# Two graph attention layers over listed neighbours with gathered rows

A Trainium2 kernel in Tile, and a series of changes to it. Each change is traced through the code, then its result is given.

The kernel builds a neighbour list for each node from `adj`, sorts the nodes by list length, and runs two attention layers over units of up to four groups of 32 nodes. In each layer `gathers` fills rows of a ring in SBUF by indirect DMA from the `pool` queue, `dve` forms the scores, `act` takes the exponential, and `pe` sums the weighted rows into the PSUM tile `po`. The result `y` is transposed through `ps_t` tiles, multiplied by a weight matrix into `ps_m` tiles, normalised and scattered out. The `InOrder` wrappers keep the wrapped instructions of each engine in the order of the code, while Tile adds the semaphores and gives tiles their slots. Within a layer `gathers` refills a ring row only after its index is in `self.free`, which happens once both half products that read it have been issued.

## The inputs

The reference program's inputs, by name, type and shape:

~~~text
x: float32 [2708, 1024]
adj: int32 [2708, 2708]
L0_gnn_Wf: float32 [1024, 1024]
L0_gnn_bf: float32 [1024]
L0_gnn_Wg: float32 [1024, 1024]
L0_gnn_bg: float32 [1024]
L0_gnn_W: float32 [1024, 1024]
L0_gnn_bW: float32 [1024]
L1_gnn_W: float32 [1024, 1024]
L1_gnn_a1: float32 [1024, 1]
L1_gnn_a2: float32 [1024, 1]
~~~

## The kernel

This version passes the check below. Parts that the changes do not touch are left out, as marked.

~~~python
from contextlib import ExitStack
import concourse.bass as bass
import concourse.tile as tile
from concourse import mybir
from concourse.masks import make_identity
from concourse._compat import with_exitstack
F32 = mybir.dt.float32
BF16 = mybir.dt.bfloat16
I32 = mybir.dt.int32
AF = mybir.ActivationFunctionType
ALU = mybir.AluOpType
AX = mybir.AxisListType
NEG = -9000000000000000.0
BIG = 3.4028234663852886e38
SLOPE = 0.2
EPS = 1e-5
def split_nodes(n):
    if n % 128 == 0:
        return [128] * (n // 128)
    nb = n // 128 + 1
    for k in range(nb):
        last = n - 128 * (nb - 1 - k) - 112 * k
        if 96 < last <= 128:
            return [128] * (nb - 1 - k) + [112] * k + [last]
    raise ValueError(n)
CAP = 40
NONE = 8192
SORTED = [10] + [7] * 4 + [6] * 13 + [5] * 30 + [4] * 28 + [3] * 9
BLOCKS = [
# ... lines 30 to 38 left out
GROUPS = [84]
# ... lines 40 to 42 left out
TILES = [SORTED[_g] for _g in GROUPS]
class InOrder:
    def __init__(self, tc, engine):
        self.tc, self.engine, self.last = tc, engine, None
    def __getattr__(self, name):
        op = getattr(self.engine, name)
        def run(*args, **kwargs):
            made = self.tc.keep_in_program_order(op(*args, **kwargs))
            if self.last is not None:
                self.tc.add_manual_dep(
                    made.ins, self.last,
                    mybir.DependencyInfo(mybir.DependencyClass.NoSync, mybir.DependencyReason.DATA),
                    reason="in order")
            self.last = made.ins.name
            return made
        return run
@with_exitstack
def tile_two_graph_attention_layers(
# ... lines 61 to 80 left out
def listed_path(ctx, tc, x, adj, Wf, bf, Wg, bg, W, bW, W1, a1, a2, out):
    nc = tc.nc
    P = 128
    N, D = x.shape
    KC = D // P
    H = D // 512
    TW = D + 16
    NB = (N + P - 1) // P
    nsize = [min(P, N - P * b) for b in range(NB)]
    NG = (N + 31) // 32
    nrows = [32] + [P] * (NB - 1)
    valid = [N - 32 * (NG - 1)] + [P] * (NB - 1)
    start = [0] + [valid[0] + P * b for b in range(NB - 1)]
    groups = [[0]] + [list(range(g, g + 4)) for g in range(1, NG, 4)]
    QT = CAP // 4
    Q = 4
    assert len(TILES) == NG == 4 * NB - 3 and max(TILES) <= QT
    R0, R1 = 20, 32
    covers = lambda r: next(g for g in range(1, NG + 1, 4) if sum(TILES[:g]) >= r)
    NSL0 = covers(R1)
    pe, dve, act, pool, sp = (InOrder(tc, e) for e in (nc.tensor, nc.vector, nc.scalar, nc.gpsimd, nc.sync))
    const = ctx.enter_context(tc.tile_pool(name="const", bufs=1))
    small = ctx.enter_context(tc.tile_pool(name="small", bufs=3))
    dram = ctx.enter_context(tc.tile_pool(name="dram", bufs=1, space=bass.MemoryType.DRAM))
    ps_t = ctx.enter_context(tc.tile_pool(name="ps_t", bufs=2, space=bass.MemoryType.PSUM))
    ps_m = ctx.enter_context(tc.tile_pool(name="ps_m", bufs=2, space=bass.MemoryType.PSUM))
    ps_s = ctx.enter_context(tc.tile_pool(name="ps_s", bufs=1, space=bass.MemoryType.PSUM))
    LD = dram.tile([N * Q, QT], I32, name="LD")
    T1 = dram.tile([N, TW], F32, name="T1")
    X1S = dram.tile([N, D], F32, name="X1S")
    ident = const.tile([P, P], F32, name="ident")
    make_identity(nc, ident)
    misc = const.tile([P, 8], F32, name="misc")
    ones, s0, bad = misc[:, 0:1], misc[:, 1:2], misc[:, 4:8]
    nc.gpsimd.memset(ones, 1.0)
    ones3 = const.tile([35, P], BF16, name="ones3")
    nc.gpsimd.memset(ones3, 1.0)
    stack = const.tile([P, 32], F32, name="stack")
    rep = const.tile([P, Q, 32], F32, name="rep")
    quad = const.tile([P, Q], F32, name="quad")
    nc.gpsimd.memset(quad, 0.0)
    for q in range(Q):
        rows = slice(32 * q, 32 * q + 32)
        nc.gpsimd.tensor_copy(stack[rows], ident[rows, rows])
        nc.gpsimd.memset(quad[rows, q:q + 1], 1.0)
    for q in range(Q):
        nc.gpsimd.tensor_copy(rep[:, q, :], stack)
    rep = rep.rearrange("p q i -> p (q i)")
    SL = const.tile([P, NG, QT], I32, name="SL")
    SL0 = const.tile([P, NSL0, QT], I32, name="SL0")
    ids = const.tile([P, NB], I32, name="ids")
    nc.gpsimd.memset(ids[:, 0:1], 0)
    idq = const.tile([P, NG], I32, name="idq")
    flag = const.tile([1, 1], I32, name="flag")
    f1 = const.tile([P, NB], F32, name="f1")
    nc.gpsimd.memset(f1, 0.0)
    rows3 = const.tile([35, D], BF16, name="rows3")
    c3, b3 = rows3[0:3], rows3[32:35]
    scores = [const.tile([P, Q, QT], F32, name=f"scores{i}") for i in range(2)]
    for t in scores:
        nc.gpsimd.memset(t, 0.0)
    def gather(engine, dst, table, idx, rows=N):
        engine.indirect_dma_start(
            out=dst, out_offset=None, in_=table,
            in_offset=bass.IndirectOffsetOnAxis(ap=idx, axis=0), bounds_check=rows - 1, oob_is_err=False)
    wm = ctx.enter_context(tc.tile_pool(name="wm", bufs=1))
    M = wm.tile([P, KC, D], F32, name="M")
    rb = wm.tile([P, D], F32, name="rb")
    u1b = wm.tile([P, D], F32, name="u1b")
    u2b = wm.tile([P, D], F32, name="u2b")
    NSEG, SEG = 20, 136
    NCL = QT + 1
    with tc.tile_pool(name="pre", bufs=1) as pre:
        iota = pre.tile([P, N], F32, name="iota")
        nc.gpsimd.iota(iota, pattern=[[-1, N]], base=NONE, channel_multiplier=0,
                       allow_small_or_imprecise_dtypes=True)
        L = pre.tile([P, NB, CAP], F32, name="L")
        PL = pre.tile([P, NB, Q, QT], I32, name="PL")
        tot = pre.tile([P, NB], F32, name="tot")
        cnt = pre.tile([P, NB], F32, name="cnt")
        cls = pre.tile([P, NB], F32, name="cls")
# ... lines 162 to 164 left out
        none = pre.tile([P, 1], F32, name="none")
        nc.gpsimd.memset(none, float(NONE))
        def ramp(name, count, step, base, dtype=F32, part=0):
            t = pre.tile([P, count], dtype, name=name)
            nc.gpsimd.iota(t, pattern=[[step, count]], base=base, channel_multiplier=part,
                           allow_small_or_imprecise_dtypes=True)
            return t
        fours = ramp("fours", QT, 4, 0)
        classes = ramp("classes", NCL, 1, 0)
        lows = ramp("lows", 32, 1, 0)
        highs = pre.tile([P, NG], F32, name="highs")
        rows512 = ramp("rows512", NB, 512, 0)
        part4 = ramp("part4", 1, 0, 0, part=4)
        lower = pre.tile([P, P], BF16, name="lower")
# ... lines 179 to 181 left out
        early = pre.tile([P, NB, NB], F32, name="early")
# ... lines 183 to 185 left out
        onesb = pre.tile([P, P], BF16, name="onesb")
        nc.gpsimd.memset(onesb, 1.0)
        qcol = pre.tile([P, 1], F32, name="qcol")
# ... lines 189 to 203 left out
        with tc.tile_pool(name="adjp", bufs=3) as adjp, tc.tile_pool(name="cands", bufs=2) as cands, \
                tc.tile_pool(name="wt", bufs=1) as wt, tc.tile_pool(name="stage", bufs=3) as stage:
            def row_parts(rest, dst):
                for i in range(3):
                    t = pre.tile([1, 512], BF16, name="part", bufs=2)
                    nc.gpsimd.tensor_copy(t, rest)
                    nc.gpsimd.dma_start(dst[i:i + 1], t)
                    if i < 2:
                        nxt = pre.tile([1, 512], F32, name="rest", bufs=3)
                        nc.gpsimd.tensor_tensor(nxt, rest, t, op=ALU.subtract)
                        rest = nxt
            WfT = wt.tile([P, KC, D], F32, name="WfT")
            half_tile = lambda: wt.tile([P, KC, 512], F32, name="halfT", bufs=2)
# ... lines 217 to 221 left out
            def load_weights(upto):
                while len(loaded) < min(upto, len(order)):
                    w, k = order[len(loaded)]
                    t = stage.tile([P, D], F32, name="rows")
                    act.dma_start(t, w[k * P:(k + 1) * P, :])
                    loaded.append(t)
            at = iter(range(len(order)))
            def turned(dst):
                n = next(at)
                load_weights(n + 3)
                t = loaded[n]
                for k0 in range(0, KC, 4):
                    pt = ps_t.tile([P, 4, P], F32, name="pt")
                    for i in range(4):
                        pe.transpose(pt[:, i, :], t[:, (k0 + i) * P:(k0 + i + 1) * P], ident)
                    act.copy(dst[:, k0:k0 + 4, :], pt)
            def weights():
                late = []
                def flush():
                    while late:
                        late.pop(0)()
                def m_product(k, h):
                    pm = ps_m.tile([P, H, 512], F32, name="pm")
                    for i in range(KC):
                        pe.matmul(pm[:, 0, :], WfT[:, i, k * P:(k + 1) * P], WgT[h][:, i, :],
                                  start=(i == 0), stop=(i == KC - 1))
                    late.append(lambda: act.copy(M[:, k, h * 512:(h + 1) * 512], pm[:, 0, :]))
                def c_product(h):
                    half = slice(h * 512, (h + 1) * 512)
                    pm = ps_m.tile([P, H, 512], F32, name="pm")
# ... lines 252 to 256 left out
                    def take():
                        crow = pre.tile([1, 512], F32, name="rest", bufs=3)
                        act.copy(crow, pm[0:1, 0, :])
                        act.copy(rb[64:128, half], pm[64:128, 0, :])
                        for q in range(2):
                            act.copy(rb[32 * q:32 * q + 32, half], pm[64 + 32 * q:96 + 32 * q, 0, :])
                        row_parts(crow, c3[:, half])
                    late.append(take)
                def u_product(h, wT):
                    half = slice(h * 512, (h + 1) * 512)
                    pm = ps_m.tile([P, H, 512], F32, name="pm")
# ... lines 268 to 271 left out
                    def take():
                        for j, u in enumerate((u1b, u2b)):
                            mine, other = 64 * j, 64 - 64 * j
                            act.copy(u[mine:mine + 64, half], pm[mine:mine + 64, 0, :])
                            for q in (0, 32):
                                act.copy(u[other + q:other + q + 32, half], pm[mine + q:mine + q + 32, 0, :])
                    late.append(take)
                four = pre.tile([32, P], F32, name="four")
                for i, v in enumerate((bg, bf, a1, a2)):
                    act.dma_start(four[8 * i:8 * i + 8], v.rearrange("(k p) -> k p" if i < 2 else "(k p) o -> k (p o)", p=P))
                cols = pre.tile([P, 4, KC], F32, name="cols")
# ... lines 283 to 286 left out
                pt = ps_t.tile([P, 4, P], F32, name="pt")
# ... lines 288 to 291 left out
                for k in range(KC):
# ... lines 293 to 297 left out
                    if k in (2, 5):
                        half = slice(k // 3 * 512, k // 3 * 512 + 512)
                        brow = pre.tile([1, 512], F32, name="rest", bufs=3)
# ... lines 301 to 305 left out
                t = pre.tile([P, KC], F32, name="bfbg")
                t1 = pre.tile([P, 1], F32, name="bfbg1")
                nc.vector.scalar_tensor_tensor(t, bfc, 1.0, bgc, op0=ALU.mult, op1=ALU.mult, accum_out=t1)
                pt = ps_t.tile([P, 4, P], F32, name="pt")
# ... lines 310 to 333 left out
            def lists(b):
                n = nsize[b]
                t = adjp.tile([P, N], I32, name="adj")
# ... lines 337 to 341 left out
                cand = cands.tile([P, NSEG, 8], F32, name="cand")
# ... lines 343 to 350 left out
                j2 = cands.tile([P, CAP], F32, name="j2")
                nc.vector.tensor_scalar(j2[:n], L[:n, b, :], 0.0, 0.0, op0=ALU.is_gt, op1=ALU.add,
                                        accum_out=cnt[:n, b:b + 1])
                j3 = cands.tile([P, QT], F32, name="j3")
                nc.vector.tensor_scalar(j3[:n], fours[:n], cnt[:n, b:b + 1], 0.0, op0=ALU.is_lt, op1=ALU.add,
                                        accum_out=cls[:n, b:b + 1])
            def keep_lists(b):
                n = nsize[b]
                act.activation(PL[:n, b], L[:n, b].rearrange("p (t q) -> p q t", q=Q), AF.Relu,
                                     scale=-1.0, bias=none[:n])
                act.dma_start(LD.rearrange("(n q) t -> n (q t)", q=Q)[b * P:b * P + n, :],
                                    PL[:n, b].rearrange("p q t -> p (q t)"))
# ... lines 363 to 376 left out
        eq = pre.tile([P, NB, NCL], F32, name="eq")
        gt = pre.tile([P, NB, NCL], F32, name="gt")
        nc.vector.tensor_tensor(eq, bc(cls, 2, [P, NB, NCL]), bc(classes, 1, [P, NB, NCL]), op=ALU.is_equal)
        nc.vector.tensor_tensor(gt, bc(cls, 2, [P, NB, NCL]), bc(classes, 1, [P, NB, NCL]), op=ALU.is_gt)
        sumb = pre.tile([P, 2, NCL], BF16, name="sumb")
# ... lines 382 to 384 left out
        pt = ps_t.tile([P, 4, P], F32, name="pt")
        pe.matmul(pt[:, 0, :NCL], lower, sumb[:, 0, :], start=True, stop=False)
        pe.matmul(pt[:, 0, :NCL], onesb, sumb[:, 1, :], start=False, stop=True)
        same = pre.tile([P, NB, NB], F32, name="same")
        nc.vector.tensor_tensor(same, bc(cls, 2, [P, NB, NB]), bc(cls, 1, [P, NB, NB]), op=ALU.is_equal)
        nc.vector.tensor_mul(same, same, early)
        rank = pre.tile([P, 2, NB], F32, name="rank")
# ... lines 392 to 394 left out
        ranki = pre.tile([P, NB], I32, name="ranki")
        nc.vector.tensor_add(ranki, rank[:, 0, :], rank[:, 1, :])
        hl = pre.tile([P, 2, NB], I32, name="hl")
        nc.vector.tensor_scalar(hl[:, 0, :], ranki, 5, None, op0=ALU.logical_shift_right)
        nc.vector.tensor_scalar(hl[:, 1, :], ranki, 31, None, op0=ALU.bitwise_and)
        hlf = pre.tile([P, 2, NB], F32, name="hlf")
        nc.vector.tensor_copy(hlf, hl)
        low = pre.tile([P, NB, 32], F32, name="low")
        nc.vector.tensor_tensor(low, bc(hlf[:, 1, :], 2, [P, NB, 32]), bc(lows, 1, [P, NB, 32]), op=ALU.is_equal)
        low4 = pre.tile([P, NB, 2, 32], BF16, name="low4")
        act.activation(low4[:, :, 0, :], low, AF.Copy, scale=part4)
        nc.vector.tensor_tensor(low4[:, :, 1, :], low, bc(rows512, 2, [P, NB, 32]), op=ALU.mult)
        hot = pre.tile([P, NB, NG], BF16, name="hot")
# ... lines 408 to 411 left out
        pt = ps_t.tile([P, 4, P], F32, name="pt")
# ... lines 413 to 416 left out
        at64 = pre.tile([64, NG], F32, name="at64")
        nc.vector.tensor_copy(at64, pt[:64, 0, :NG])
        pt = ps_t.tile([P, 4, P], F32, name="pt")
# ... lines 420 to 426 left out
        t = pre.tile([P, NB], F32, name="badt")
        nc.vector.scalar_tensor_tensor(t, tot, 1.0, cnt, op0=ALU.mult, op1=ALU.not_equal, accum_out=bad[:, 1:2])
        t = pre.tile([P, NB], F32, name="badu")
        nc.vector.tensor_scalar(t, cnt, 0.0, 0.0, op0=ALU.is_equal, op1=ALU.add, accum_out=bad[:, 2:3])
        t = pre.tile([P, NB], F32, name="badv")
        nc.vector.tensor_scalar(t, L[:, :, 0], float(NONE), 0.0, op0=ALU.is_gt, op1=ALU.add,
                                accum_out=bad[:, 3:4])
    def turn(rows, n, dst, halves=False):
        pts = []
        for k0 in range(0, KC, 4):
            pt = ps_t.tile([P, 4, P], F32, name="pt")
            at = slice(64, 64 + n) if halves and k0 and n < P else slice(0, n)
            for k in range(4):
                pe.transpose(pt[:, k, :n], rows[at, (k0 + k) * P:(k0 + k + 1) * P], ident[at, at])
            pts.append(pt)
        yield
        for k0, pt in zip(range(0, KC, 4), pts):
            if halves and k0 and n == P:
                for a, b in ((0, 64), (64, 0)):
                    act.copy(dst[:, k0:k0 + 4, a:a + 64], pt[:, :, b:b + 64])
            else:
                act.copy(dst[:, k0:k0 + 4, :n], pt[:, :, :n])
    def product(n, xT, w, row=None):
        pm = ps_m.tile([P, H, 512], F32, name="pm")
        for h in range(H):
            half_product(pm, h, n, xT, w, row)
        return pm
    def half_product(pm, h, n, xT, w, row=None):
        c = slice(h * 512, (h + 1) * 512)
        if row is not None:
            pe.matmul(pm[:n, h, :], ones3[row:row + 3, :n], rows3[row:row + 3, c], start=True, stop=False)
        for k in range(KC):
            pe.matmul(pm[:n, h, :], xT[:, k, :n], w[:, k, c],
                      start=(row is None and k == 0), stop=(k == KC - 1))
    def two_products(n, xT, w, row=None):
        halves = [ps_m.tile([P, H, 512], F32, name="pm") for h in range(H)]
        for h in range(H):
            half_product(halves[h], h, n, xT, w, row)
        return halves
    def split_product(xT, w, parts, row=None, pm=None):
        pm = ps_m.tile([P, H, 512], F32, name="pm") if pm is None else pm
        for h in range(H):
            c = slice(h * 512, (h + 1) * 512)
            if row is not None:
                pe.matmul(pm[:32, h, :], ones3[row:row + 3, :32], rows3[row:row + 3, c], start=True, stop=False)
            for k in range(KC // Q):
                for p in range(Q):
                    i = p * KC // Q + k
                    pe.matmul(pm[32 * p:32 * p + 32, h, :], xT[:, i, :32], w[:, i, c],
                              start=(k == 0 and (row is None or p > 0)), stop=(k + 1 == KC // Q))
        yield
        act.copy(parts, flat(pm))
        yield
        pm = ps_m.tile([P, H, 512], F32, name="pm")
        for h in range(H):
            pe.matmul(pm[:, h, :], rep, parts[:, h * 512:(h + 1) * 512], start=True, stop=True)
        return pm
    def whole(steps):
        while True:
            try:
                next(steps)
            except StopIteration as end:
                return end.value
    flat = lambda pm: pm.rearrange("p h d -> p (h d)")
    def scatter(table, idx, src):
        pool.indirect_dma_start(
            out=table, out_offset=bass.IndirectOffsetOnAxis(ap=idx, axis=0), in_=src,
            in_offset=None, bounds_check=N - 1, oob_is_err=False)
    def norm(z, n, made=None):
        st = small.tile([P, H, 6], F32, name="bst")
        mv = small.tile([P, 2], F32, name="mv")
# ... lines 498 to 502 left out
        var, r, t = (small.tile([P, 1], F32, name=s) for s in ("var", "rstd", "newton"))
        dve.tensor_scalar(var[:n], mv[:n, 1:2], EPS, None, op0=ALU.add)
        ri, ti = r.bitcast(I32), t.bitcast(I32)
        dve.tensor_scalar(ti[:n], var.bitcast(I32)[:n], 1, None, op0=ALU.logical_shift_right)
        dve.tensor_scalar(ri[:n], ti[:n], -1.0, float(0x5F3759DF), op0=ALU.mult, op1=ALU.add)
        for _ in range(3):
            dve.tensor_scalar(t[:n], var[:n], r[:n], r[:n], op0=ALU.mult, op1=ALU.mult)
            dve.tensor_scalar(t[:n], t[:n], -0.5, 1.5, op0=ALU.mult, op1=ALU.add)
            dve.tensor_scalar(r[:n], r[:n], t[:n], None, op0=ALU.mult)
        sh = small.tile([P, 1], F32, name="sh")
# ... lines 513 to 515 left out
    MOST = max(sum(TILES[g] for g in gs) for gs in groups)
    class Unit:
        pass
    def cut(most, turns, order):
        units, at = [], 0
        for i, b in enumerate(order):
            u = Unit()
            u.b, u.gs, u.at = b, groups[b], at
            u.G, u.T, u.n = len(u.gs), max(TILES[g] for g in u.gs), nrows[b]
            u.tiles = [(k, g, t) for k, g in enumerate(u.gs) for t in range(TILES[g])]
            u.col = {(k, t): m for m, (k, g, t) in enumerate(u.tiles)}
            u.tiles.sort(key=lambda m: (m[0] // turns, m[2]))
            u.sc = scores[i % 2][:, :u.G, :u.T]
            assert len(u.tiles) <= min(most, MOST)
            at += len(u.tiles)
            units.append(u)
        return units
    class Layer:
        def __init__(self, units, rings, width, table, stp):
            self.units, self.table, self.width, self.stp = units, table, width, stp
            self.first = {g: i for i, g in enumerate(g for u in units for g in u.gs)}
            self.slots = [(t, i) for t in rings for i in range(t.shape[1])]
            self.count = len(self.slots)
            self.order = [(u, g, t) for u in units for _, g, t in u.tiles]
            assert all(self.first[g] < NSL0 for _, g, _ in self.order[:self.count])
            self.next, self.free, self.most = 0, set(), len(self.order)
        def rows(self, m):
            t, k = self.slots[m % self.count]
            return t[:, k, :self.width]
        def gathers(self):
            while self.next < min(self.most, len(self.order)) and (self.next < self.count or self.next - self.count in self.free):
                u, g, t = self.order[self.next]
                idx = SL[:, g, t:t + 1] if self.next >= self.count else SL0[:, self.first[g], t:t + 1]
                gather(pool, self.rows(self.next), self.table, idx)
                self.next += 1
        def soft(self, u):
            sc, shape = u.sc, [P, u.G, u.T]
            mq = small.tile([P, Q], F32, name="mq")
            dve.tensor_reduce(mq[:, :u.G], sc, AX.X, ALU.max)
            m4 = small.tile([32, Q, Q], F32, name="m4")
            for q in range(Q):
                dve.tensor_copy(m4[:, :u.G, q], mq[32 * q:32 * q + 32, :u.G])
            m1 = small.tile([32, Q], F32, name="m1")
            dve.tensor_reduce(m1[:, :u.G], m4[:, :u.G, :], AX.X, ALU.max)
            for q in range(Q):
                dve.tensor_copy(mq[32 * q:32 * q + 32, :u.G], m1[:, :u.G])
            dve.tensor_tensor(sc, sc, mq[:, :u.G].unsqueeze(2).to_broadcast(shape), op=ALU.subtract)
            act.activation(sc, sc, AF.Exp)
            u.st = self.stp.tile([P, MOST, 32], F32, name="st")
            k = 0
            while k < u.G:
                n, t = 1, TILES[u.gs[k]]
                while k + n < u.G and TILES[u.gs[k + n]] == t:
                    n += 1
                c, some = u.col[k, 0], [P, n, t, 32]
                dve.tensor_tensor(u.st[:, c:c + n * t, :].rearrange("p (g t) i -> p g t i", g=n),
                                  sc[:, k:k + n, :t].unsqueeze(3).to_broadcast(some),
                                  stack.unsqueeze(1).unsqueeze(1).to_broadcast(some), op=ALU.mult)
                k += n
            u.rs = small.tile([P, Q], F32, name="rs")
            dve.tensor_reduce(u.rs[:, :u.G], sc, AX.X, ALU.add)
        def sums(self, u, po, hooks, y):
            pt = ps_t.tile([P, 4, P], F32, name="pt")
            place = lambda k, h: 32 * ((k + 2 * h) % 4)
            for h in range(H):
                for k in range(u.G):
                    j = place(k, h)
                    pe.matmul(pt[j:j + 32, 0, h:h + 1], stack, u.rs[:, k:k + 1], start=True, stop=True)
            ri = small.tile([P, H], F32, name="ri")
            spans = [(slice(0, P), slice(0, H))] if u.G == 4 else \
                [(slice(j, j + 32), slice(h, h + 1)) for h in range(H) for j in (place(0, h),)]
            for rows, h in spans:
                dve.reciprocal(ri[rows, h], pt[rows, 0, h])
            index = {(k, t): m for m, (k, g, t) in enumerate(u.tiles)}
            queues = []
            for c in range(4):
                two = [(k, h) for h, k in enumerate((c, (c + 2) % 4)) if k < u.G]
                queues.append([(k, h, t) for t in range(u.T) for k, h in two if t < TILES[u.gs[k]]])
            done, halves = 0, {}
            while any(queues):
                now = [q.pop(0) for q in queues if q]
                for k, h, t in now:
                    j = place(k, h)
                    pe.matmul(po[j:j + 32, h, :], u.st[:, u.col[k, t], :],
                              self.rows(u.at + index[k, t])[:, h * 512:(h + 1) * 512],
                              start=(t == 0), stop=(t == TILES[u.gs[k]] - 1))
                for k, h, t in now:
                    halves[k, t] = halves.get((k, t), 0) + 1
                    if halves[k, t] == H:
                        self.free.add(u.at + index[k, t])
                        self.gathers()
                        for f in hooks.get(done, []):
                            f()
                        done += 1
            for k, fs in sorted(hooks.items()):
                if k >= done:
                    for f in fs:
                        f()
            for h in range(H):
                rows = slice(0, P) if u.G == 4 else slice(place(0, h), place(0, h) + 32)
                c = slice(h * 512, (h + 1) * 512)
                act.activation(y[rows, c], po[rows, h, :], AF.Copy, scale=ri[rows, h:h + 1])
    def masked(u):
        o = small.tile([P, Q, QT], F32, name="off")[:, :u.G, :u.T]
        dve.tensor_scalar(o, SL[:, u.gs[0]:u.gs[0] + u.G, :u.T], float(N), -1e30, op0=ALU.is_ge, op1=ALU.mult)
        return o
    def load_lists(b):
        for g in groups[b]:
            gather(pool, SL[:, g, :], LD[:, :], idq[:, g:g + 1], N * Q)
    def spread(v, n, name):
        qd = small.tile([P, Q], F32, name=name)
        dve.tensor_scalar(qd[:n], quad[:n], v, None, op0=ALU.mult)
        return qd
    ring = ctx.enter_context(tc.tile_pool(name="ring", bufs=1)).tile([P, R0, TW], F32, name="ring")
    with ExitStack() as s0s:
        new_pool = lambda name, bufs: s0s.enter_context(tc.tile_pool(name=name, bufs=bufs))
        Wt = new_pool("w0", 1).tile([P, KC, D], F32, name="Wt")
        tp, frp = new_pool("tp", 2), new_pool("frp", Q)
        stp, xp, yp, jp = (new_pool(n, 1) for n in ("stp0", "xp", "yp", "jp0"))
        zs = new_pool("zp", 1).tile([P, TW], F32, name="z")
        seq = [1, 0, *range(2, NB)]
        units = cut(R0, 2, seq)
        lay = Layer(units, [ring], D, x, stp)
        xb, q, qd, F, Fr, xTs, yTs, Wp, y, Z = ({} for _ in range(10))
        def load_x(b):
            xb[b] = xp.tile([P, D], F32, name="xb") if b > 0 else zs[:, :D]
            gather(pool, xb[b][:nrows[b]], x, ids[:nrows[b], b:b + 1])
        def dot(a, v, n, col):
            j = jp.tile([P, D], BF16, name="j")
            dve.scalar_tensor_tensor(j[:n], a, 1.0, v[:n], op0=ALU.mult, op1=ALU.mult, accum_out=col)
        def q_dot(b):
            n = nrows[b]
            qs = small.tile([P, 1], F32, name="qs")
            dot(xb[b][:n], rb, n, qs[:n])
            qd[b] = spread(qs[:n], n, "qd")
        def q_spread(b):
            n = nrows[b]
            pt = ps_t.tile([P, 4, P], F32, name="pt")
            pe.matmul(pt[:, 0, :Q], rep[:n], qd.pop(b)[:n], start=True, stop=True)
            yield
            q[b] = small.tile([P, Q], F32, name="q")
            dve.tensor_scalar(q[b], pt[:, 0, :Q], s0, None, op0=ALU.add)
        def x_turn(b):
            xTs[b] = tp.tile([P, KC, P], F32, name="xT")
            for _ in turn(xb[b], nrows[b], xTs[b]):
                pass
        def f_product(b):
            F[b] = product(nrows[b], xTs.pop(b), M, 0)
        def replicate(b, k):
            Fr[b, k] = frp.tile([P, D], F32, name="Fr")
            for p in range(Q):
                act.copy(Fr[b, k][32 * p:32 * p + 32, :], flat(F[b])[32 * k:32 * k + 32, :])
        def dots(u, lo, hi):
            for m in range(lo, hi):
                k, g, t = u.tiles[m]
                dot(lay.rows(u.at + m), Fr[u.b, k], P, u.sc[:, k, t:t + 1])
        def soft(u):
            dve.tensor_tensor(u.sc, u.sc, q[u.b][:, :u.G].unsqueeze(2).to_broadcast([P, u.G, u.T]), op=ALU.add)
            dve.scalar_tensor_tensor(u.sc, u.sc, 0.0, masked(u), op0=ALU.max, op1=ALU.add)
            lay.soft(u)
        def load_residual(b):
            t, at = lay.slots[(lay.next + b + 2 - NB) % lay.count]
            Z[b] = zs if b + 2 < NB else t[:, at, :]
            gather(pool, Z[b][:nrows[b], :D], x, ids[:nrows[b], b:b + 1])
        def close(b):
            n, m, z = nrows[b], valid[b], Z.pop(b)
            pm = Wp.pop(b)
            def add(h):
                c = slice(h * 512, (h + 1) * 512)
                dve.tensor_add(z[:n, c], pm[h][:n, h, :], z[:n, c])
# ... lines 686 to 700 left out
        def first_gathers(g0, g1):
            at = lay.first[g0]
            dve.tensor_scalar(SL0[:, at:at + g1 - g0], SL[:, g0:g1, :], float(N - 1), None, op0=ALU.min)
            lay.gathers()
# ... lines 705 to 729 left out
        xTs[2] = tp.tile([P, KC, P], F32, name="xT")
        turn2 = turn(xb[2], nrows[2], xTs[2])
        next(turn2)
        small_f = split_product(xTs.pop(0), M, yp.tile([P, D], F32, name="y"), 0,
                                ps_s.tile([P, H, 512], F32, name="po"))
        next(small_f)
        for k in range(Q):
            Fr[1, k] = frp.tile([P, D], F32, name="Fr")
# ... lines 738 to 763 left out
        for k, u in enumerate(units):
# ... lines 765 to 769 left out
            po = ps_s.tile([P, H, 512], F32, name="po")
            y[b] = yp.tile([P, D], F32, name="y")
# ... lines 772 to 795 left out
            if back is not None and nxt is not None:
# ... lines 797 to 799 left out
                else:
                    Wp[back] = whole(split_product(yTs.pop(back)[0], Wt, frp.tile([P, D], F32, name="Fr"), 32))
# ... lines 802 to 813 left out
            yT = tp.tile([P, KC, P], F32, name="xT")
            steps = turn(y[b], nrows[b], yT, halves=True)
            next(steps)
            yTs[b] = yT, steps
            if k + 2 == NB:
                for _ in steps:
                    pass
            if k + 4 < NB and not first:
                load_lists(seq[k + 4])
            if nxt is not None:
                dots(nxt, 0, len(nxt.tiles))
            for _ in spreading:
                pass
            if nxt is not None:
                soft(nxt)
            if back is not None:
                closing = close(back)
                next(closing)
        b = NB - 1
        load_residual(b)
        for _ in yTs[b][1]:
            pass
        Wp[b] = two_products(P, yTs.pop(b)[0], Wt, 32)
        for _ in closing:
            pass
        for _ in close(b):
            pass
    with ExitStack() as s1s:
        new_pool = lambda name, bufs: s1s.enter_context(tc.tile_pool(name=name, bufs=bufs))
        tp, yp, zp, ovp = (new_pool(n, 1) for n in ("tp1", "yp1", "zp1", "ovp"))
        stp = new_pool("stp1", 2)
        x1 = [rb, u1b]
        z1 = [u2b, zp.tile([P, D], F32, name="z1")]
        more = new_pool("ring1", 1).tile([P, R1 - R0, TW], F32, name="more")
        order1 = sorted(range(NB), key=lambda b: (sum(TILES[g] for g in groups[b]), b))
        units = cut(R1, Q, order1)
        lay = Layer(units, [ring, more], TW, T1[:, :], stp)
        done1 = {b: i for i, b in enumerate(order1)}
        for u in units:
            g, at = u.gs[0], lay.first[u.gs[0]]
            if u.at < lay.count:
                dve.tensor_scalar(SL0[:, at:at + u.G], SL[:, g:g + u.G, :], float(N - 1), None, op0=ALU.min)
        fq = ovp.tile([P, NB, Q], F32, name="fq")
        f1q = ovp.tile([P, NB, Q], F32, name="f1q")
        dve.tensor_tensor(fq, f1.unsqueeze(2).to_broadcast([P, NB, Q]), quad.unsqueeze(1).to_broadcast([P, NB, Q]),
                          op=ALU.mult)
        pt = ps_t.tile([P, 4, P], F32, name="pt")
        pe.matmul(pt[:, 0, :Q * NB], rep, fq.rearrange("p b q -> p (b q)"), start=True, stop=True)
        dve.tensor_copy(f1q.rearrange("p b q -> p (b q)"), pt[:, 0, :Q * NB])
        def scores1(u):
            for k, g in enumerate(u.gs):
                at = [lay.slots[(u.at + m) % lay.count] for m, tile in enumerate(u.tiles) if tile[0] == k]
                t0 = 0
                while t0 < len(at):
                    t, s = at[t0]
                    step = at[t0 + 1][1] - s if t0 + 1 < len(at) and at[t0 + 1][0] is t else 0
                    c = 1
                    while step > 0 and t0 + c < len(at) and at[t0 + c][0] is t and at[t0 + c][1] == s + c * step:
                        c += 1
                    dve.tensor_scalar(u.sc[:, k, t0:t0 + c], t[:, s:s + (c - 1) * step + 1:max(step, 1), D],
                                      f1q[:, u.b, k:k + 1], None, op0=ALU.add)
                    t0 += c
            dve.scalar_tensor_tensor(u.sc, u.sc, SLOPE, u.sc, op0=ALU.mult, op1=ALU.max)
            dve.tensor_add(u.sc, u.sc, masked(u))
            lay.soft(u)
        def close1(b, pm):
            m, xt, z = valid[b], x1[done1[b] % 2], z1[done1[b] % 2]
            sp.dma_start(xt[:m], X1S[start[b]:start[b] + m, :])
            last = b == order1[-1]
            def add(h):
                c = slice(h * 512, (h + 1) * 512)
                dve.scalar_tensor_tensor(z[:m, c], pm[h][:m, h, :], 0.0, xt[:m, c], op0=ALU.max, op1=ALU.add)
            if not last:
                dve.scalar_tensor_tensor(z[:m], flat(pm)[:m], 0.0, xt[:m], op0=ALU.max, op1=ALU.add)
            for _ in norm(z, m, add if last else None):
                pass
            yield
            scatter(out, ids[:m, b:b + 1], z[:m])
        over = ovp.tile([P, NG, QT], F32, name="over")
        def mark_over(b):
            for g in groups[b]:
                if g == 0:
                    for q in range(Q):
                        pool.memset(over[32 * q:32 * q + valid[0], 0, TILES[0]:], 1.0)
                elif TILES[g] < QT:
                    pool.memset(over[:, g, TILES[g]:], 1.0)
        def count_over():
            dve.scalar_tensor_tensor(over, SL, float(N), over, op0=ALU.is_lt, op1=ALU.mult)
            dve.tensor_reduce(bad[:, 0:1], over, AX.XY, ALU.add)
            dve.tensor_reduce(bad[:, 0:1], bad, AX.X, ALU.add)
            pt = ps_t.tile([P, 4, P], F32, name="pt")
            pe.matmul(pt[0:1, 0, 0:1], bad[:, 0:1], ones, start=True, stop=True)
            act.copy(flag, pt[0:1, 0, 0:1])
        lay.gathers()
        pool.memset(over, 0.0)
        scores1(units[0])
        closing = iter(())
        for k, u in enumerate(units):
            b = u.b
            po = ps_s.tile([P, H, 512], F32, name="po")
            y = yp.tile([P, D], F32, name="y1")
            lay.sums(u, po, {6: [lambda s=closing: [None for _ in s]]}, y)
            yT = tp.tile([P, KC, P], F32, name="yT")
            for _ in turn(y, nrows[b], yT, halves=True):
                pass
            if k + 1 == NB:
                prod = two_products(P, yT, M)
            elif b > 0:
                prod = product(P, yT, M)
            else:
                prod = whole(split_product(yT, M, z1[1]))
# ... lines 925 to 927 left out
            if k == NB // 2 + 1:
                count_over()
            if k + 1 < NB:
                scores1(units[k + 1])
            closing = close1(b, prod)
            if k + 1 < NB:
                next(closing)
            if k + 2 == NB:
                unfit = nc.values_load(flag[0:1, 0:1])
        for _ in closing:
            pass
    return unfit
@with_exitstack
def general_path(
# ... lines 942 to 955 left out
):
    nc = tc.nc
    P = 128
    N, D = x.shape
    KC = D // P
    H = D // 512
    size = split_nodes(N)
    NB = len(size)
    off = [sum(size[:i]) for i in range(NB)]
    groups = []
    for i in range(NB):
        if groups and len(groups[-1]) < 4 and size[groups[-1][0]] >= size[i] and (
                size[groups[-1][0]] == size[i] or i == NB - 1):
            groups[-1].append(i)
        else:
            groups.append([i])
    NG = len(groups)
    gw = [sum(size[i] for i in g) for g in groups]
    goff = [off[g[0]] for g in groups]
    const = ctx.enter_context(tc.tile_pool(name="const", bufs=1))
    small = ctx.enter_context(tc.tile_pool(name="small", bufs=2))
    dram = ctx.enter_context(tc.tile_pool(name="dram", bufs=1, space=bass.MemoryType.DRAM))
    ps_m = ctx.enter_context(tc.tile_pool(name="ps_m", bufs=2, space=bass.MemoryType.PSUM))
    ps_t = ctx.enter_context(tc.tile_pool(name="ps_t", bufs=2, space=bass.MemoryType.PSUM))
    ps_o = ctx.enter_context(tc.tile_pool(name="ps_o", bufs=2, space=bass.MemoryType.PSUM))
    fts = dram.tile([NB * P, D], F32, name="fts")
    x1s = dram.tile([N, D], F32, name="x1s")
    V = const.tile([P, NB, D], F32, name="V")
    VT = V.rearrange("p b (k n) -> p b k n", k=KC)
    G = const.tile([P, KC * N], F32, name="G")
    gT = G.rearrange("p (k n) -> p k n", k=KC)
    ident = const.tile([P, P], F32, name="ident")
    make_identity(nc, ident)
    eps = const.tile([P, 1], F32, name="eps")
    nc.vector.memset(eps, EPS)
    bft = const.tile([P, KC], F32, name="bft")
    bgt = const.tile([P, KC], F32, name="bgt")
    f1 = const.tile([P, NB], F32, name="f1")
    f2 = const.tile([P, NB], F32, name="f2")
    turn = [0]
    def evac(dst, src):
        turn[0] += 1
        if turn[0] % 2:
            nc.vector.tensor_copy(dst, src)
        else:
            nc.scalar.copy(dst, src)
    def transpose_rows(rows, n, dst):
        for k0 in range(0, KC, 4):
            pt = ps_t.tile([P, 4, P], F32, name="pt")
            for k in range(4):
                nc.tensor.transpose(pt[:, k, :n], rows[:n, (k0 + k) * P:(k0 + k + 1) * P], ident[:n, :n])
            evac(dst[:, k0:k0 + 4, :n], pt[:, :, :n])
    with tc.tile_pool(name="wring", bufs=8) as wring, tc.tile_pool(name="bwp", bufs=1) as bwp:
# ... lines 1009 to 1011 left out
        NXS = (KC * N - xs0) // D
        def load_x(i):
            xs = G[:, xs0 + (i % NXS) * D:xs0 + (i % NXS + 1) * D]
            nc.sync.dma_start(xs[:size[i]], x[off[i]:off[i] + size[i], :])
            return xs
        def x_group(g):
            rows = [load_x(i) for i in groups[g]]
            for i, r in zip(groups[g], rows):
                transpose_rows(r, size[i], VT[:, i])
        def f_group(g):
# ... lines 1022 to 1025 left out
            for o in range(KC):
                pm = ps_m.tile([P, 512], F32, name="pm")
# ... lines 1028 to 1043 left out
        bw2 = bwp.tile([H, 512], F32, name="bw2")
# ... lines 1045 to 1052 left out
        for o in range(KC):
            t = wring.tile([P, KC, P], F32, tag="w", name="wg")
# ... lines 1055 to 1057 left out
        for o in range(KC):
            for g in range(NG):
                ib, w = groups[g], size[groups[g][0]]
                nb = len(ib)
                pm = ps_m.tile([P, 512], F32, name="pm")
# ... lines 1063 to 1067 left out
            t = wring.tile([P, D], F32, tag="w", name="ww")
            nc.sync.dma_start(t, W[o * P:(o + 1) * P, :])
            ww.append(t)
        for i in range(NB):
            n = size[i]
            po = ps_o.tile([P, H, 512], F32, name="po")
# ... lines 1074 to 1081 left out
    att = ctx.enter_context(tc.tile_pool(name="att", bufs=2))
    S, NM, RS = {}, {}, {}
    def mask_chunk(i, g):
        n, s = size[i], S[i][:size[i], goff[g]:goff[g] + gw[g]]
        ad = ADJ[i, g][:n, :gw[g]]
        m = ad.bitcast(F32)
        nc.vector.tensor_scalar(m, ad, 0.0, BIG, op0=ALU.is_gt, op1=ALU.mult)
        nc.vector.scalar_tensor_tensor(s, m, NEG, s, op0=ALU.add, op1=ALU.min)
    ADJ = {}
    def load_adj(i, g):
        t = att.tile([P, 512], I32, name="adj")
        nc.sync.dma_start(t[:size[i], :gw[g]], adj[off[i]:off[i] + size[i], goff[g]:goff[g] + gw[g]])
        ADJ[i, g] = t
    def soft(i):
        n = size[i]
        NM[i] = small.tile([P, 1], F32, name="nm")
        RS[i] = small.tile([P, 1], F32, name="rs")
        nc.vector.tensor_reduce(NM[i][:n], S[i][:n], AX.X, ALU.max, negate=True)
        nc.scalar.activation(S[i][:n], S[i][:n], AF.Exp, bias=NM[i][:n], accum_out=RS[i][:n])
    def attend(i, hooks):
        n = size[i]
        po = ps_o.tile([P, H, 512], F32, name="po")
        def turn_group(q):
            pt = ps_t.tile([P, 4, P], F32, name="pt")
            for b, j in enumerate(groups[q]):
                nc.tensor.transpose(pt[:size[j], b, :n], S[i][:n, off[j]:off[j] + size[j]], ident[:n, :n])
            st = att.tile([P, 4, P], F32, name="sT")
            jn = [size[j] for j in groups[q]]
            if len(set(jn)) == 1:
                evac(st[:jn[0], :len(jn), :n], pt[:jn[0], :len(jn), :n])
            else:
                for b, m in enumerate(jn):
                    evac(st[:m, b, :n], pt[:m, b, :n])
            return st
# ... lines 1116 to 1126 left out
    def finish(i, po, xt, zt, res, dst, relu):
# ... lines 1128 to 1130 left out
        ri = small.tile([P, 1], F32, name="ri")
        nc.vector.reciprocal(ri[:n], RS[i][:n])
        st = small.tile([P, H, 6], F32, name="bst")
        mv = small.tile([P, 2], F32, name="mv")
# ... lines 1135 to 1144 left out
        sd = small.tile([P, 1], F32, name="sd")
# ... lines 1146 to 1149 left out
    def scores0(i):
        n = size[i]
        fT = att.tile([P, KC, P], F32, name="fT", bufs=1)
        nc.sync.dma_start(fT[:, :, :n], fts[i * P:(i + 1) * P, :].rearrange("p (k n) -> p k n", k=KC)[:, :, :n])
        S[i] = att.tile([P, N], F32, name="S")
        for g in range(NG):
            load_adj(i, g)
            pm = ps_m.tile([P, 512], F32, name="pm")
# ... lines 1158 to 1188 left out
    def x1_block(i):
        r = rot[i % 4]
        nc.sync.dma_start(r[:size[i]], x1s[off[i]:off[i] + size[i], :])
        transpose_rows(r, size[i], xT1[i % 2])
    x1_block(0)
    for i in range(NB):
# ... lines 1195 to 1197 left out
        po = ps_o.tile([P, H, 512], F32, name="po")
# ... lines 1199 to 1207 left out
        pt = ps_t.tile([P, 4, P], F32, name="pt")
        nc.tensor.transpose(pt[:, 0, :n], f2[:n, i:i + 1].to_broadcast([n, P]), ident[:n, :n])
        evac(f2b[:, off[i]:off[i] + n], pt[:, 0, :n])
    def score1(i, g):
        n = size[i]
        if g == 0:
            S[i] = att.tile([P, N], F32, name="S")
        load_adj(i, g)
        s = S[i][:n, goff[g]:goff[g] + gw[g]]
        nc.scalar.activation(s, f2b[:n, goff[g]:goff[g] + gw[g]], AF.Identity, bias=f1[:n, i:i + 1])
        nc.vector.scalar_tensor_tensor(s, s, SLOPE, s, op0=ALU.mult, op1=ALU.max)
        mask_chunk(i, g)
# ... lines 1220 to 1230 left out
_INS = ['x', 'adj', 'L0_gnn_Wf', 'L0_gnn_bf', 'L0_gnn_Wg', 'L0_gnn_bg', 'L0_gnn_W', 'L0_gnn_bW',
        'L1_gnn_W', 'L1_gnn_a1', 'L1_gnn_a2']
_OUTS = [((2708, 1024), 'float32')]
def kernel(**inputs):
# ... lines 1235 to 1241 left out
    for name in _INS:
        a = _np.ascontiguousarray(inputs[name])
        arrays[f"in_{name}_dram"] = a
        args.append(nc.dram_tensor(f"in_{name}_dram", a.shape, _mybir.dt.from_np(a.dtype), kind="ExternalInput").ap())
    for i, (shape, dtype) in enumerate(_OUTS):
        dt = _mybir.dt.from_np(_np.dtype(dtype))
        args.append(nc.dram_tensor(f"out_{i}_dram", shape, dt, kind="ExternalOutput").ap())
# ... lines 1249 to 1254 left out
~~~

## The check

Each version is built for the chip and then run in the instruction-level simulator with its race detector on. The run must end, and the outputs must be finite and agree with the reference within bounds. A version can fail by a data race (a PSUM bank conflict among them), a semaphore race, a deadlock, NaN or inf, wrong values, a read of memory that it has not written, or a refusal by the build. The simulator fills memory that was never written with NaN and refuses most reads of bytes that still belong to an earlier tile. Tile gives a tile its slot at its first write; tiles of one tag take their slots in the order in which the code first writes them, while other ready work may be reordered; a deadlock over slots is found when the kernel is built.

## Change 1, to the kernel above

This one passes the check and is taken as given; a later change starts from it.

~~~diff
--- before.py
+++ after.py
@@ -84,7 +84,7 @@
     N, D = x.shape
     KC = D // P
     H = D // 512
-    TW = D + 16
+    TW = D + 4
     NB = (N + P - 1) // P
     nsize = [min(P, N - P * b) for b in range(NB)]
     NG = (N + 31) // 32
@@ -110,8 +110,7 @@
     X1S = dram.tile([N, D], F32, name="X1S")
     ident = const.tile([P, P], F32, name="ident")
     make_identity(nc, ident)
-    misc = const.tile([P, 8], F32, name="misc")
-    ones, s0, bad = misc[:, 0:1], misc[:, 1:2], misc[:, 4:8]
+    ones = const.tile([P, 1], F32, name="ones")
     nc.gpsimd.memset(ones, 1.0)
     ones3 = const.tile([35, P], BF16, name="ones3")
     nc.gpsimd.memset(ones3, 1.0)
@@ -132,8 +131,10 @@
     nc.gpsimd.memset(ids[:, 0:1], 0)
     idq = const.tile([P, NG], I32, name="idq")
     flag = const.tile([1, 1], I32, name="flag")
+    bad = const.tile([P, 4], F32, name="bad")
     f1 = const.tile([P, NB], F32, name="f1")
     nc.gpsimd.memset(f1, 0.0)
+    s0 = const.tile([P, 1], F32, name="s0")
     rows3 = const.tile([35, D], BF16, name="rows3")
     c3, b3 = rows3[0:3], rows3[32:35]
     scores = [const.tile([P, Q, QT], F32, name=f"scores{i}") for i in range(2)]
~~~

## Change 2, on top of change 1

~~~diff
--- before.py
+++ after.py
@@ -141,7 +141,7 @@
     for t in scores:
         nc.gpsimd.memset(t, 0.0)
     def gather(engine, dst, table, idx, rows=N):
-        engine.indirect_dma_start(
+        return engine.indirect_dma_start(
             out=dst, out_offset=None, in_=table,
             in_offset=bass.IndirectOffsetOnAxis(ap=idx, axis=0), bounds_check=rows - 1, oob_is_err=False)
     wm = ctx.enter_context(tc.tile_pool(name="wm", bufs=1))
@@ -532,23 +532,39 @@
             units.append(u)
         return units
     class Layer:
-        def __init__(self, units, rings, width, table, stp):
-            self.units, self.table, self.width, self.stp = units, table, width, stp
+        def __init__(self, units, rings, width, table, stp, batched, flight=None):
+            self.flight, self.issued = flight, []
+            self.units, self.table, self.width, self.stp, self.batched = units, table, width, stp, batched
             self.first = {g: i for i, g in enumerate(g for u in units for g in u.gs)}
             self.slots = [(t, i) for t in rings for i in range(t.shape[1])]
             self.count = len(self.slots)
             self.order = [(u, g, t) for u in units for _, g, t in u.tiles]
             assert all(self.first[g] < NSL0 for _, g, _ in self.order[:self.count])
             self.next, self.free, self.most = 0, set(), len(self.order)
+        def marks(self, tiles):
+            return (4, 12, tiles) if self.batched else range(1, tiles + 1)
         def rows(self, m):
             t, k = self.slots[m % self.count]
             return t[:, k, :self.width]
-        def gathers(self):
+        def gathers(self, latest=None):
+            ready = []
             while self.next < min(self.most, len(self.order)) and (self.next < self.count or self.next - self.count in self.free):
-                u, g, t = self.order[self.next]
-                idx = SL[:, g, t:t + 1] if self.next >= self.count else SL0[:, self.first[g], t:t + 1]
-                gather(pool, self.rows(self.next), self.table, idx)
+                ready.append(self.next)
                 self.next += 1
+            if latest is not None and latest + self.count in ready:
+                ready.remove(latest + self.count)
+                ready.insert(0, latest + self.count)
+            for m in ready:
+                u, g, t = self.order[m]
+                idx = SL[:, g, t:t + 1] if m >= self.count else SL0[:, self.first[g], t:t + 1]
+                made = gather(pool, self.rows(m), self.table, idx)
+                if self.flight is not None:
+                    if len(self.issued) >= self.flight:
+                        tc.add_manual_dep(
+                            made.ins, self.issued[-self.flight],
+                            mybir.DependencyInfo(mybir.DependencyClass.Sync, mybir.DependencyReason.DATA),
+                            reason="gathers in flight")
+                    self.issued.append(made.ins.name)
         def soft(self, u):
             sc, shape = u.sc, [P, u.G, u.T]
             mq = small.tile([P, Q], F32, name="mq")
@@ -592,7 +608,8 @@
             for c in range(4):
                 two = [(k, h) for h, k in enumerate((c, (c + 2) % 4)) if k < u.G]
                 queues.append([(k, h, t) for t in range(u.T) for k, h in two if t < TILES[u.gs[k]]])
-            done, halves = 0, {}
+            done, halves, freed = 0, {}, []
+            marks = self.marks(len(u.tiles))
             while any(queues):
                 now = [q.pop(0) for q in queues if q]
                 for k, h, t in now:
@@ -636,7 +653,7 @@
         zs = new_pool("zp", 1).tile([P, TW], F32, name="z")
         seq = [1, 0, *range(2, NB)]
         units = cut(R0, 2, seq)
-        lay = Layer(units, [ring], D, x, stp)
+        lay = Layer(units, [ring], D, x, stp, False)
         xb, q, qd, F, Fr, xTs, yTs, Wp, y, Z = ({} for _ in range(10))
         def load_x(b):
             xb[b] = xp.tile([P, D], F32, name="xb") if b > 0 else zs[:, :D]
@@ -848,7 +865,7 @@
         more = new_pool("ring1", 1).tile([P, R1 - R0, TW], F32, name="more")
         order1 = sorted(range(NB), key=lambda b: (sum(TILES[g] for g in groups[b]), b))
         units = cut(R1, Q, order1)
-        lay = Layer(units, [ring, more], TW, T1[:, :], stp)
+        lay = Layer(units, [ring, more], TW, T1[:, :], stp, True, 5)
         done1 = {b: i for i, b in enumerate(order1)}
         for u in units:
             g, at = u.gs[0], lay.first[u.gs[0]]
~~~

The change makes `gather` return its instruction, adds `marks`, `freed` and `latest` to `Layer`, and gives layer one's gathers a limit of five in flight. Two things are to be checked: whether each `Sync` dependency on `issued[-self.flight]` points to a gather that can finish without the waiting one, and whether `gathers` still fills each `ring` or `more` row only after its index is in `self.free`.

`made.ins.name` is appended to `self.issued` after each layer-one gather, so `issued[-self.flight]` names the gather five earlier on `pool`. The arguments of `add_manual_dep` stand as in `InOrder.run`: the later instruction first, the earlier name second. The Trainium skill's page "DMA: Bandwidth & Descriptors" says that a semaphore wait happens on the issuing sequencer and that the DMA engines do not wait on semaphores. When `pool` reaches gather n, gather n − 5 has already been dispatched, so it finishes without n. Layer zero leaves `flight` at `None` and gets no such edge.

The `while` condition is unchanged: index m enters `ready` if m < `self.count`, or if m − `self.count` is in `self.free`. `sums` still calls `self.gathers()` with `latest` as `None`, so the `for` loop issues in rising order. In layer one row m shares slot m % 32 with m − 32, and `self.free.add` runs after both matmuls of that row, when `halves[k, t] == H`. Each refill is therefore traced behind the readers of its row, and Tile orders the two.

Verdict: it passes the check.

Result: the version passed the check.

## Change 3, on top of change 2

~~~diff
--- before.py
+++ after.py
@@ -620,8 +620,11 @@
                 for k, h, t in now:
                     halves[k, t] = halves.get((k, t), 0) + 1
                     if halves[k, t] == H:
-                        self.free.add(u.at + index[k, t])
-                        self.gathers()
+                        freed.append(u.at + index[k, t])
+                        if done + 1 in marks:
+                            self.free.update(freed)
+                            self.gathers(freed[-1])
+                            freed = []
                         for f in hooks.get(done, []):
                             f()
                         done += 1
@@ -858,8 +861,8 @@
             pass
     with ExitStack() as s1s:
         new_pool = lambda name, bufs: s1s.enter_context(tc.tile_pool(name=name, bufs=bufs))
-        tp, yp, zp, ovp = (new_pool(n, 1) for n in ("tp1", "yp1", "zp1", "ovp"))
-        stp = new_pool("stp1", 2)
+        yp, zp, ovp = (new_pool(n, 1) for n in ("yp1", "zp1", "ovp"))
+        stp, tp = (new_pool(n, 2) for n in ("stp1", "tp1"))
         x1 = [rb, u1b]
         z1 = [u2b, zp.tile([P, D], F32, name="z1")]
         more = new_pool("ring1", 1).tile([P, R1 - R0, TW], F32, name="more")
@@ -926,33 +929,41 @@
         pool.memset(over, 0.0)
         scores1(units[0])
         closing = iter(())
+        turned = {}
         for k, u in enumerate(units):
             b = u.b
             po = ps_s.tile([P, H, 512], F32, name="po")
             y = yp.tile([P, D], F32, name="y1")
-            lay.sums(u, po, {6: [lambda s=closing: [None for _ in s]]}, y)
+            lay.sums(u, po, {12: [lambda s=closing: [None for _ in s]]}, y)
+            closing = iter(())
+            prods = {c: product(P, turned.pop(c), M) for c in list(turned)}
             yT = tp.tile([P, KC, P], F32, name="yT")
-            for _ in turn(y, nrows[b], yT, halves=True):
-                pass
-            if k + 1 == NB:
-                prod = two_products(P, yT, M)
-            elif b > 0:
-                prod = product(P, yT, M)
+            steps = turn(y, nrows[b], yT, halves=True)
+            next(steps)
+            if b == 0:
+                for _ in steps:
+                    pass
+                prods[b] = whole(split_product(yT, M, z1[1]))
             else:
-                prod = whole(split_product(yT, M, z1[1]))
+                turned[b] = yT
             for i in (2 * k, 2 * k + 1):
                 if i < NB:
                     mark_over(i)
+            if k + 1 < NB:
+                scores1(units[k + 1])
+            for _ in steps:
+                pass
             if k == NB // 2 + 1:
                 count_over()
-            if k + 1 < NB:
-                scores1(units[k + 1])
-            closing = close1(b, prod)
-            if k + 1 < NB:
+            for c, pm in prods.items():
+                closing = close1(c, pm)
                 next(closing)
             if k + 2 == NB:
                 unfit = nc.values_load(flag[0:1, 0:1])
+        prod = two_products(P, turned.pop(b), M)
         for _ in closing:
+            pass
+        for _ in close1(b, prod):
             pass
     return unfit
 @with_exitstack
~~~

The change frees ring rows in batches at `marks`, gives `tp1` two buffers, and delays the `product` and `close1` of every block but 0 by one unit. Two things are to be checked: whether every `pt` written between `next(steps)` and the draining of `steps` can get one of the two `ps_t` slots, and whether each `turned` block reaches `close1` once, with its `yT`, `x1` and `z1` buffers intact.

`next(steps)` writes two `pt` tiles, for `k0` 0 and 4, and they hold both `ps_t` slots until the `act` copies in the draining loop. Between the two stand `mark_over`, on `pool`, and `scores1`, whose printed body and `lay.soft` create only `small` and `st` tiles; its one `act` instruction is the `Exp`. For `b == 0` the drain follows at once. `count_over` and the next `sums` ask for a `pt` after the drain, behind copies that `act` issues earlier. Every request gets a slot.

Block 0 has one group of at most 10 tiles, the others at least 4 × 3 = 12, so it is first in `order1` and fills `prods` itself. Each later block enters `turned` once and is popped by the next unit's `product`, or by `two_products` after the loop. That `product` precedes the next `yT`, and `tp1` holds two. `prods` never holds more than one entry. Buffers alternate by `done1[b] % 2`; the hook at 12, the loop behind the tiles, or the drain after the last unit scatters z before a later `close1` writes again. All three stay intact.

Verdict: it passes the check.

Result: the version passed the check.

## Change 4, on top of change 2

~~~diff
--- before.py
+++ after.py
@@ -110,7 +110,8 @@
     X1S = dram.tile([N, D], F32, name="X1S")
     ident = const.tile([P, P], F32, name="ident")
     make_identity(nc, ident)
-    ones = const.tile([P, 1], F32, name="ones")
+    misc = const.tile([P, 8], F32, name="misc")
+    ones, s0, bad = misc[:, 0:1], misc[:, 1:2], misc[:, 4:8]
     nc.gpsimd.memset(ones, 1.0)
     ones3 = const.tile([35, P], BF16, name="ones3")
     nc.gpsimd.memset(ones3, 1.0)
@@ -620,8 +621,11 @@
                 for k, h, t in now:
                     halves[k, t] = halves.get((k, t), 0) + 1
                     if halves[k, t] == H:
-                        self.free.add(u.at + index[k, t])
-                        self.gathers()
+                        freed.append(u.at + index[k, t])
+                        if done + 1 in marks:
+                            self.free.update(freed)
+                            self.gathers(freed[-1])
+                            freed = []
                         for f in hooks.get(done, []):
                             f()
                         done += 1
~~~

The change frees ring rows in batches at `marks` and brings back the `misc` tile with its views, ahead of the existing `bad` and `s0` tiles. Two things are to be checked: whether every user of `ones`, `s0` and `bad` sees one written buffer under the final binding of its name, and whether every row in `freed` reaches `self.free` before the next unit needs the gather that refills it.

The line after `misc` binds `ones`, `s0` and `bad` to views, and the `memset` below it writes column 0 through `ones`. Further down, `bad = const.tile([P, 4], F32, name="bad")` and `s0 = const.tile([P, 1], F32, name="s0")` bind two of the names again, ahead of `rows3` and of `pre`. The `accum_out` writes to `bad` and the bodies of `count_over` and `q_spread` run after that, so they use the new tiles. The views left on columns 1 and 4 to 7 of `misc` have no reader under those names, and `ones` stays on its written column.

Layer one's `marks` are `(4, 12, tiles)`. When the last row of a unit finishes, `done + 1` equals `len(u.tiles)`, so `self.free.update(freed)` takes in all that is left, for 3 tiles or for 20. `gathers` then issues each index m with m − 32 below the next unit's `at`, which is 32 rows from `at` on, up to the end of the order. A unit has at most `R0` = 20 tiles, so its refills are issued before `scores1` reads them.

Verdict: it passes the check.

Result: the version passed the check.

## Change 5, on top of change 2

~~~diff
--- before.py
+++ after.py
@@ -620,8 +620,11 @@
                 for k, h, t in now:
                     halves[k, t] = halves.get((k, t), 0) + 1
                     if halves[k, t] == H:
-                        self.free.add(u.at + index[k, t])
-                        self.gathers()
+                        freed.append(u.at + index[k, t])
+                        if done + 1 in marks:
+                            self.free.update(freed)
+                            self.gathers(freed[-1])
+                            freed = []
                         for f in hooks.get(done, []):
                             f()
                         done += 1
@@ -858,8 +861,8 @@
             pass
     with ExitStack() as s1s:
         new_pool = lambda name, bufs: s1s.enter_context(tc.tile_pool(name=name, bufs=bufs))
-        tp, yp, zp, ovp = (new_pool(n, 1) for n in ("tp1", "yp1", "zp1", "ovp"))
-        stp = new_pool("stp1", 2)
+        yp, zp, ovp = (new_pool(n, 1) for n in ("yp1", "zp1", "ovp"))
+        stp, tp = (new_pool(n, 2) for n in ("stp1", "tp1"))
         x1 = [rb, u1b]
         z1 = [u2b, zp.tile([P, D], F32, name="z1")]
         more = new_pool("ring1", 1).tile([P, R1 - R0, TW], F32, name="more")
@@ -926,20 +929,23 @@
         pool.memset(over, 0.0)
         scores1(units[0])
         closing = iter(())
+        turned = {}
         for k, u in enumerate(units):
             b = u.b
             po = ps_s.tile([P, H, 512], F32, name="po")
             y = yp.tile([P, D], F32, name="y1")
-            lay.sums(u, po, {6: [lambda s=closing: [None for _ in s]]}, y)
+            lay.sums(u, po, {12: [lambda s=closing: [None for _ in s]]}, y)
+            closing = iter(())
+            prods = {c: product(P, turned.pop(c), M) for c in list(turned)}
             yT = tp.tile([P, KC, P], F32, name="yT")
-            for _ in turn(y, nrows[b], yT, halves=True):
-                pass
-            if k + 1 == NB:
-                prod = two_products(P, yT, M)
-            elif b > 0:
-                prod = product(P, yT, M)
+            steps = turn(y, nrows[b], yT, halves=True)
+            next(steps)
+            if b == 0:
+                for _ in steps:
+                    pass
+                prods[b] = whole(split_product(yT, M, z1[1]))
             else:
-                prod = whole(split_product(yT, M, z1[1]))
+                turned[b] = yT
             for i in (2 * k, 2 * k + 1):
                 if i < NB:
                     mark_over(i)
@@ -947,12 +953,17 @@
                 count_over()
             if k + 1 < NB:
                 scores1(units[k + 1])
-            closing = close1(b, prod)
-            if k + 1 < NB:
+            for _ in steps:
+                pass
+            for c, pm in prods.items():
+                closing = close1(c, pm)
                 next(closing)
             if k + 2 == NB:
                 unfit = nc.values_load(flag[0:1, 0:1])
+        prod = two_products(P, turned.pop(b), M)
         for _ in closing:
+            pass
+        for _ in close1(b, prod):
             pass
     return unfit
 @with_exitstack
~~~

The change frees ring rows in batches at `marks`, doubles `tp1`, delays the `product` and `close1` of every block but 0 by one unit, and drains `steps` after `count_over` and `scores1`. Two things are to be checked: whether each delayed `product` reaches `close1` once with its `yT`, `x1` and `z1` intact, and whether `count_over`'s `pt` can get a `ps_t` slot in the order `act` runs its copies.

Block 0 has at most 10 tiles and the other blocks at least 4 × 3 = 12, so it comes first in `order1` and goes through `split_product` at once. Each later block enters `turned` once and is popped once, by the next unit's `product` or by `two_products`. `tp1` has two `yT` buffers, and `x1` and `z1` alternate by `done1[b] % 2`, with the scatter in the next `sums` or behind the loop. This place holds.

At `k == NB // 2 + 1`, which is 12, `b` is not 0, so `next(steps)` has written two `pt` tiles and their copies are not yet issued. Both slots of `ps_t` are held. `count_over` now makes a third `pt`, first written by `pe.matmul(pt[0:1, 0, 0:1], bad[:, 0:1], ones, ...)`. That matmul waits for a slot. A slot is released by the `act.copy` calls into `yT`, which are issued when `steps` is drained. `InOrder` places them behind `act.copy(flag, pt[0:1, 0, 0:1])`, and this copy waits for the matmul. The circle is closed with no free slot.

Verdict: it deadlocks.

Result: the version deadlocked.

~~~text
DeadlockException: Deadlock detected!
Tile pt_11357 (needed by I-11358, InstMatmult from kernel.py::50) is waiting for a slot of tag 'pt' (without tag= or offset=, a tile's tag is its name) of pool 'ps_t' (bufs=2); all of that tag's slots are held by pt_11344, pt_11349.
If the tiles on a line above must be live at the same time, raise bufs= for their tag or give some of them another tag.
  line 1278, in kernel: with _tile.TileContext(nc) as tc:
~~~
